# Both LayerNorm normalisations moved from the vector engine to the scalar engine, with precomputed shift terms

A Trainium2 kernel in raw Bass, reviewed for correctness before it was run.

## The reference

~~~python
import numpy as np
import jax
import jax.numpy as jnp
def _softmax(x, axis=-1):
    return jax.nn.softmax(x, axis=axis)
def _gelu(x):
    return jax.nn.gelu(x, approximate=True)
def _silu(x):
    return jax.nn.silu(x)
def _sigmoid(x):
    return jax.nn.sigmoid(x)
def _layernorm(x, axis=-1, eps=1e-05):
    m = jnp.mean(x, axis=axis, keepdims=True)
    v = jnp.var(x, axis=axis, keepdims=True)
    return (x - m) / jnp.sqrt(v + eps)
def _scatter_add(tgt, idx, src, axis=0):
    return tgt.at[idx].add(src)
def _segment_sum(src, seg, n):
    return jax.ops.segment_sum(src, seg, n)
kernel_name = 'mk_xattn_ffn_d1_seqx_r8_f3c8b1'
def setup_inputs(seed: int=0):
    np.random.seed(seed)
    _w = jnp.asarray
    def _rec_inputs():
        import jax
        import jax.numpy as jnp
        _rk = jax.random.key(seed)
        x = -0.0002928 + 1 * jax.random.normal(jax.random.fold_in(_rk, 1), (64, 64, 256), jnp.float32)
        _lenS = 64 - jax.random.randint(jax.random.fold_in(_rk, 7), (64,), 0, max(1, 64 // 4) + 1, jnp.int32)
        _lenS2 = 64 - jax.random.randint(jax.random.fold_in(_rk, 8), (64,), 0, max(1, 64 // 4) + 1, jnp.int32)
        _ctx_2048P = jax.random.normal(jax.random.fold_in(_rk, 11), (64, 16, 256), jnp.float32)
        _ctx_2048c = jax.random.dirichlet(jax.random.fold_in(_rk, 511), 0.3 * jnp.ones((16,), jnp.float32), (64, 64))
        _ctx_2048t = jnp.einsum('bsk,bkd->bsd', _ctx_2048c, _ctx_2048P)
        _ctx_2048t = _ctx_2048t * jax.lax.rsqrt(jnp.mean(jnp.square(_ctx_2048t)) + 1e-12) * 0.953939
        ctx_2048 = -1.39393e-06 + 0.999914 * (_ctx_2048t + 0.3 * jax.random.normal(jax.random.fold_in(_rk, 611), (64, 64, 256), jnp.float32))
        return (x, ctx_2048)
    x, ctx_2048 = _rec_inputs()
    def _L0_xattn_setup():
        import math
        import jax, jax.numpy as jnp
        import numpy as np
        N_HEADS = 8
        CHANNELS = 64
        K_CH = CHANNELS // N_HEADS
        THETA = 10000.0
        def _rope_freqs(length, dim):
            inv_freq = 1.0 / THETA ** (jnp.arange(0, dim, 2, dtype=jnp.float32) / dim)
            f = jnp.arange(length, dtype=jnp.float32)[:, None] * inv_freq[None, :]
            return jnp.concatenate([f, f], axis=-1)
        def _apply_rotary(pos, t):
            half = t.shape[-1] // 2
            rot = jnp.concatenate([-t[..., half:], t[..., :half]], axis=-1)
            return t * jnp.cos(pos) + rot * jnp.sin(pos)
        def _proj(inp, W, b):
            return jnp.einsum('oc,bct->bot', W, inp) + b[None, :, None]
        key = jax.random.key(seed)
        ks = jax.random.split(key, 10)
        B, C, T = (4, CHANNELS, 256)
        bound = math.sqrt(6.0 / (C + C))
        def w(k):
            return jax.random.uniform(k, (C, C), jnp.float32, -bound, bound)
        return {'x': jax.random.normal(ks[0], (B, C, T), jnp.float32), 'c': jax.random.normal(ks[1], (B, C, T), jnp.float32), 'Wq': w(ks[2]), 'bq': jnp.zeros((C,), jnp.float32), 'Wk': w(ks[3]), 'bk': jnp.zeros((C,), jnp.float32), 'Wv': w(ks[4]), 'bv': jnp.zeros((C,), jnp.float32), 'Wo': w(ks[5]), 'bo': jnp.zeros((C,), jnp.float32)}
    _L0_xattn_all = _L0_xattn_setup()
    _L0_xattn_in = {k: v for k, v in _L0_xattn_all.items() if k in ('Wq', 'bq', 'Wk', 'bk', 'Wv', 'bv', 'Wo', 'bo')}
    del _L0_xattn_all
    def _L0_ffn_setup():
        import jax, jax.numpy as jnp
        import numpy as np
        TOPK = 2
        NORM_TOPK = True
        SCALE = 1.0
        EPS = 1e-09
        key = jax.random.key(seed)
        ks = jax.random.split(key, 9)
        h, i, E = (256, 128, 16)
        std = 0.02
        return {'x': jax.random.normal(ks[0], (1, 256, h), jnp.float32), 'Wr': jax.random.normal(ks[1], (E, h), jnp.float32) * std, 'bias': jnp.zeros((E,), jnp.float32), 'Wg': jax.random.normal(ks[2], (E, h, i), jnp.float32) * std, 'Wu': jax.random.normal(ks[3], (E, h, i), jnp.float32) * std, 'Wd': jax.random.normal(ks[4], (E, i, h), jnp.float32) * std, 'sWg': jax.random.normal(ks[5], (h, i), jnp.float32) * std, 'sWu': jax.random.normal(ks[6], (h, i), jnp.float32) * std, 'sWd': jax.random.normal(ks[7], (i, h), jnp.float32) * std}
    _L0_ffn_all = _L0_ffn_setup()
    _L0_ffn_in = {k: v for k, v in _L0_ffn_all.items() if k in ('Wr', 'bias', 'Wg', 'Wu', 'Wd', 'sWg', 'sWu', 'sWd')}
    del _L0_ffn_all
    return {'x': x, 'ctx_2048': ctx_2048, 'L0_xattn_Wq': _L0_xattn_in['Wq'], 'L0_xattn_bq': _L0_xattn_in['bq'], 'L0_xattn_Wk': _L0_xattn_in['Wk'], 'L0_xattn_bk': _L0_xattn_in['bk'], 'L0_xattn_Wv': _L0_xattn_in['Wv'], 'L0_xattn_bv': _L0_xattn_in['bv'], 'L0_xattn_Wo': _L0_xattn_in['Wo'], 'L0_xattn_bo': _L0_xattn_in['bo'], 'L0_ffn_Wr': _L0_ffn_in['Wr'], 'L0_ffn_bias': _L0_ffn_in['bias'], 'L0_ffn_Wg': _L0_ffn_in['Wg'], 'L0_ffn_Wu': _L0_ffn_in['Wu'], 'L0_ffn_Wd': _L0_ffn_in['Wd'], 'L0_ffn_sWg': _L0_ffn_in['sWg'], 'L0_ffn_sWu': _L0_ffn_in['sWu'], 'L0_ffn_sWd': _L0_ffn_in['sWd']}
def reference(x, ctx_2048, L0_xattn_Wq, L0_xattn_bq, L0_xattn_Wk, L0_xattn_bk, L0_xattn_Wv, L0_xattn_bv, L0_xattn_Wo, L0_xattn_bo, L0_ffn_Wr, L0_ffn_bias, L0_ffn_Wg, L0_ffn_Wu, L0_ffn_Wd, L0_ffn_sWg, L0_ffn_sWu, L0_ffn_sWd):
    import jax
    import jax.numpy as jnp
    def _L0_xattn_ref(x, c, Wq, bq, Wk, bk, Wv, bv, Wo, bo):
        import math
        import jax, jax.numpy as jnp
        import numpy as np
        N_HEADS = 8
        CHANNELS = 64
        K_CH = CHANNELS // N_HEADS
        THETA = 10000.0
        def _rope_freqs(length, dim):
            inv_freq = 1.0 / THETA ** (jnp.arange(0, dim, 2, dtype=jnp.float32) / dim)
            f = jnp.arange(length, dtype=jnp.float32)[:, None] * inv_freq[None, :]
            return jnp.concatenate([f, f], axis=-1)
        def _apply_rotary(pos, t):
            half = t.shape[-1] // 2
            rot = jnp.concatenate([-t[..., half:], t[..., :half]], axis=-1)
            return t * jnp.cos(pos) + rot * jnp.sin(pos)
        def _proj(inp, W, b):
            return jnp.einsum('oc,bct->bot', W, inp) + b[None, :, None]
        b, _, t_t = x.shape
        t_s = c.shape[2]
        q_emb = _rope_freqs(t_t, K_CH)
        k_emb = _rope_freqs(t_s, K_CH)
        def split_heads(t):
            return t.reshape(b, N_HEADS, K_CH, t.shape[2]).transpose(0, 1, 3, 2)
        q = split_heads(_proj(x, Wq, bq))
        k = split_heads(_proj(c, Wk, bk))
        v = split_heads(_proj(c, Wv, bv))
        q = _apply_rotary(q_emb, q)
        k = _apply_rotary(k_emb, k)
        scores = jnp.einsum('bhtc,bhsc->bhts', q, k) / math.sqrt(K_CH)
        p_attn = jax.nn.softmax(scores, axis=-1)
        out = jnp.einsum('bhts,bhsc->bhtc', p_attn, v)
        out = out.transpose(0, 1, 3, 2).reshape(b, N_HEADS * K_CH, t_t)
        return _proj(out, Wo, bo)
    def _L0_ffn_ref(x, Wr, bias, Wg, Wu, Wd, sWg, sWu, sWd):
        import jax, jax.numpy as jnp
        import numpy as np
        TOPK = 2
        NORM_TOPK = True
        SCALE = 1.0
        EPS = 1e-09
        b, s, h = x.shape
        E = Wr.shape[0]
        xt = x.reshape(b * s, h)
        logits = xt @ Wr.T + bias
        probs = jax.nn.softmax(logits, axis=-1)
        topk_val, topk_idx = jax.lax.top_k(probs, TOPK)
        if NORM_TOPK:
            w = topk_val / (jnp.sum(topk_val, axis=-1, keepdims=True) + EPS)
        else:
            w = topk_val
        w = w * SCALE
        g = jnp.einsum('th,ehi->tei', xt, Wg)
        u = jnp.einsum('th,ehi->tei', xt, Wu)
        y = jnp.einsum('tei,eih->teh', jax.nn.silu(g) * u, Wd)
        oh = jax.nn.one_hot(topk_idx, E, dtype=x.dtype)
        routed = jnp.einsum('tke,tk,teh->th', oh, w, y)
        shared = jax.nn.silu(xt @ sWg) * (xt @ sWu) @ sWd
        return (routed + shared).reshape(b, s, h)
    x = x + _L0_xattn_ref(_layernorm(x, axis=-1), ctx_2048, L0_xattn_Wq, L0_xattn_bq, L0_xattn_Wk, L0_xattn_bk, L0_xattn_Wv, L0_xattn_bv, L0_xattn_Wo, L0_xattn_bo)
    x = x + _L0_ffn_ref(_layernorm(x, axis=-1), L0_ffn_Wr, L0_ffn_bias, L0_ffn_Wg, L0_ffn_Wu, L0_ffn_Wd, L0_ffn_sWg, L0_ffn_sWu, L0_ffn_sWd)
    return x
_drawn_inputs = setup_inputs
def setup_inputs(seed=0):
    import zlib
    import numpy as np
    out = dict(_drawn_inputs(seed))
    spreads = {'L0_xattn_bq': (0.0, 0.1),
     'L0_xattn_bk': (0.0, 0.676),
     'L0_xattn_bv': (0.0, 0.389),
     'L0_xattn_bo': (0.0, 0.333),
     'L0_ffn_bias': (0.0, 0.8)}
    factors = {'L0_ffn_Wr': 7.57,
     'L0_ffn_Wg': 7.009,
     'L0_ffn_Wu': 6.93,
     'L0_ffn_Wd': 6.93,
     'L0_ffn_sWg': 5.048,
     'L0_ffn_sWu': 4.928,
     'L0_ffn_sWd': 4.959}
    for name, (base, spread) in spreads.items():
        noise = np.random.default_rng([zlib.crc32(name.encode()), seed]).standard_normal(out[name].shape)
        drawn = base * np.exp(spread * noise) if base else spread * noise
        out[name] = jnp.asarray(drawn.astype(out[name].dtype))
    for name, factor in factors.items():
        out[name] = (out[name] * factor).astype(out[name].dtype)
    return out
~~~

## The kernel before

This version passed the check below.

Parts that the change does not touch are left out, as marked.

~~~python
from contextlib import ExitStack
import concourse.bass as bass
from concourse import mybir
ALU = mybir.AluOpType
ACT = mybir.ActivationFunctionType
AX = mybir.AxisListType
F32 = mybir.dt.float32
BF16 = mybir.dt.bfloat16
I32 = mybir.dt.int32
class Step:
    def __init__(self, r, i=None, turn=4):
        self.r, self.i, self.turn = r, i, turn
    def batch(self, off=0):
        return self.r + off if self.i is None else self.turn * self.i + (self.r + off)
    def pair(self, off=0):
        h = (self.r + off) // 2
        return h if self.i is None else self.turn // 2 * self.i + h
    def mod(self, n, off=0):
        return (self.r + off) % n
    def odd_pair(self, off=0):
        return (self.r + off) // 2 % 2
    def value(self, per_batch, add):
        v = per_batch * self.r + add
        return v if self.i is None else (self.turn * per_batch) * self.i + v
    def pairs(self, off, per=1, add=0):
        v = per * ((self.r + off) // 2) + add
        return v if self.i is None else (self.turn // 2 * per) * self.i + v
    def turns(self, off, n, per, add=0):
        v = per * ((self.r + off) // n) + add
        return v if self.i is None else (self.turn // n * per) * self.i + v
    def has(self, off, n=64):
        return self.i is not None or 0 <= self.r + off < n
def wait(eng, sem, value, most=None):
    if isinstance(value, int):
        if most is not None:
            value = min(value, most)
        if value <= 0:
            return
    eng.wait_ge(sem, value)
def xattn_moe(nc, x, ctx_in, w6, bias6, rope, ident_in, w_router, b_router, w_gu, w_down, shared_gu, shared_down, counts, below, out):
    NB, C, T = 64, 64, 256
    P = 128
    H, D = 8, 8
    NP = NB // 2
    PARTS = 3
    KR = PARTS * PARTS * D
    MROW = 96
    SCALE = float(D) ** -0.5
    EPS = 1e-5
    E, I = 16, 128
    TT = NP
    NS = 80
    ROW = T + 4
    BIG = 1024.0
    slots = nc.dram_tensor("slots", (NS * P, ROW), F32, kind="Internal").ap()
    results = nc.dram_tensor("results", (2 * TT * P, T), F32, kind="Internal").ap()
    SLOTS = PARTS + 2 * PARTS - 1
    scratch = nc.dram_tensor("parts", (NB, SLOTS, C, T), BF16, kind="Internal").ap()
    with ExitStack() as stack:
        def sb(name, shape, dt=F32):
            return stack.enter_context(nc.sbuf_tensor(name, shape, dt))
        def psum(name):
            return stack.enter_context(nc.psum_tensor(name, [P, 512], F32))
        def sem(name):
            return stack.enter_context(nc.semaphore(name))
        X = sb("X", [P, NP, T])
        ctx_kv = sb("ctx_kv", [P, 4, T])
        ctx_k, ctx_v = ctx_kv[:, 0:2], ctx_kv[:, 2:4]
        w = sb("w", [P, 6, P])
        bias = sb("bias", [P, 6])
        beff = sb("beff", [P, 1])
        tab = sb("tab", [P, 2, T])
        ident = sb("ident", [P, P])
        ident_b = sb("ident_b", [P, P], BF16)
        eps = sb("eps", [P, 1])
        st1 = sb("st1", [P, 2, 6])
        mv1 = sb("mv1", [P, NP, 2])
        std1 = sb("std1", [P, NP])
        rstd1 = sb("rstd1", [P, NP])
        xn = sb("xn", [P, 2, T])
        work = sb("work", [P, 4, 2, T])
        rc, rs, qk, rest = [work[:, i] for i in range(4)]
        parts_sb = sb("parts_sb", [P, 2 * 2 * PARTS * T], BF16)
        parts = parts_sb[:].rearrange("p (n s k t) -> p n s k t", n=2, s=2, k=PARTS)
        QK = sb("QK", [P, 8, H, T], BF16)
        Q = [QK[:, i] for i in range(4)]
        K = [QK[:, 4 + i] for i in range(4)]
        M = sb("M", [P, 2, 2 * H])
        Mb = sb("Mb", [P, 2, 2, 2 * H], BF16)
        Mt = sb("Mt", [4 * H, 2, P], BF16)
        wide = sb("wide", [P, 8 * ROW])
        V = [wide[:, 1024 * i:1024 * i + 1024].rearrange("p (s b h e) -> p s b h e", s=2, b=2, h=H) for i in range(2)]
        Pr = [sb(f"Pr{i}", [P, 2 * T]) for i in range(H)]
        O = sb("O", [P, 2 * T])
        rden = sb("rden", [P, 16])
        On = [sb(f"On{i}", [P, 2, P]) for i in range(2)]
        OT = sb("OT", [P, T])
        st2 = sb("st2", [P, 6])
        mv2 = sb("mv2", [P, 2, 2])
        vv = sb("vv", [P, 2, 4])
        newton = sb("newton", [P, 2])
        rows = sb("rows", [P, TT, ROW])
        xT_sb = sb("xT_sb", [P, 2 * T + 4])
        xTs = [xT_sb[:, T * i:T * i + T].rearrange("p (c n) -> p c n", c=2) for i in range(2)]
        blank = xT_sb[:, T:T + ROW]
        xs = sb("xs", [P, T])
        wr = sb("wr", [P, 2, E])
        wgu = sb("wgu", [P, E, 2, 2 * I])
        wd = sb("wd", [P, E, T])
        late = parts_sb[:].bitcast(F32)
        sgu = late[:, 0:512].rearrange("p (c i) -> p c i", c=2)
        sd = late[:, 512:768]
        cnt = late[:, 768:1152]
        low = late[:, 1152:1408].rearrange("p (a n) -> p a n", a=2)
        br = sb("br", [P, E])
        LG = sb("LG", [P, TT * E])
# ... lines 117 to 141 left out
        S_BANK = ((0, 1, 2, 0, 1, 2, 0, 1), (2, 0, 1, 2, 0, 1, 2, 1))
        taken = S_BANK[0] + S_BANK[1]
        S_BACK = [[next(d for d in range(1, 9) if taken[H * m + k - d] == taken[H * m + k]) for k in range(H)]
                  for m in range(2)]
        s_x = [sem(f"s_xin{g}") for g in range(8)]
        s_w = sem("s_w")
        s_zero = sem("s_zero")
        s_wd = sem("s_wd")
        s_ck = [sem(f"s_ck{i}") for i in range(2)]
        s_cv = [sem(f"s_cv{i}") for i in range(2)]
        s_ptw = [sem(f"s_ptw{i}") for i in range(4)]
        s_stk = [sem(f"s_stk{i}") for i in range(4)]
        s_mr = [sem(f"s_mr{i}") for i in range(2)]
        s_st1 = sem("s_st1")
        s_mv1 = sem("s_mv1")
        s_std1 = sem("s_std1")
        s_rstd1 = sem("s_rstd1")
        s_xn = sem("s_xn")
        s_proj = sem("s_proj")
        s_vp = sem("s_vp")
        s_rope = sem("s_rope")
        s_qk = sem("s_qk")
        s_p1 = sem("s_p1")
        s_r1 = sem("s_r1")
        s_p2 = sem("s_p2")
        s_pt = sem("s_pt")
        s_S = sem("s_S")
        s_red = sem("s_red")
        s_hi = sem("s_hi")
        s_msp = sem("s_msp")
        s_TM = sem("s_TM")
        s_tme = sem("s_tme")
        s_ST = sem("s_ST")
# ... lines 175 to 186 left out
        s_guess = sem("s_guess")
        s_nw = sem("s_nw")
        s_vv = sem("s_vv")
        s_sh2 = sem("s_sh2")
# ... lines 191 to 197 left out
        s_id = sem("s_id")
        s_xs = sem("s_xs")
        s_xcp = sem("s_xcp")
        s_xt = sem("s_xt")
        s_xte = sem("s_xte")
        s_lg = sem("s_lg")
# ... lines 204 to 229 left out
        FIRST, LAST = -8, 69
        LOOP = (8, 56)
# ... lines 232 to 239 left out
        def implied(eng, at, sem_, value):
            if at.i is None:
                wait(eng, sem_, value)
        def apart(eng):
            eng.wait_ge(s_w, 48)
        block = stack.enter_context(nc.Block())
        @block.sync
        def _(sp):
            for g in range(2):
                sp.dma_start(X[:, 4 * g:4 * g + 4, :],
                             x.rearrange("(n p) t -> p n t", p=P)[:, 4 * g:4 * g + 4, :]).then_inc(s_x[g], 16)
            sp.dma_start(bias[:], bias6).then_inc(s_w, 16)
            sp.dma_start(tab[:], rope).then_inc(s_w, 16)
            sp.dma_start(ident[:], ident_in).then_inc(s_w, 16)
# ... lines 254 to 262 left out
            def known(index):
                if not isinstance(index, int):
                    sp.compute_val(index)
                return index
            def load(dst, sems, at, off, pair):
                p = at.odd_pair(off)
                sp.dma_start(dst[:, p:p + 1, :].rearrange("p a t -> p (a t)"),
# ... lines 270 to 280 left out
            def late_weights():
                for n in range(4):
                    sp.wait_ge(s_ptw[n], (32, 64)[n % 2] * NP // 2)
                sp.dma_start(sgu, shared_gu.rearrange("(c p) i -> p c i", p=P)).then_inc(s_wx, 16)
                for dst, src in ((sd, shared_down), (cnt, counts), (low, below)):
# ... lines 286 to 290 left out
            def step(at):
# ... lines 292 to 305 left out
                if at.has(3):
# ... lines 307 to 314 left out
                    for dst, slot, turn in ((Q[c], 0, 0), (K[c], PARTS, C * T)):
                        g = src[slot:slot + 1]
                        rows = [[turn, PARTS], [H * T, PARTS * D], [1, H * T]]
                        sp.dma_start(dst[0:KR].rearrange("r h t -> r (h t)"),
                                     bass.AP(tensor=g.tensor, offset=g.offset, ap=rows)).then_inc(s_stk[c], 16)
                if at.has(1):
                    alone(s_tme, at.value(1, 2))
# ... lines 322 to 324 left out
                if at.has(5):
# ... lines 326 to 329 left out
                    for half in range(2):
                        to = dst[bass.ds(pair, 1), half:half + 1].rearrange("n b c s t -> (n b c) s t")
                        own = parts[C * half:C * half + C, at.odd_pair(5), qk_]
                        sp.dma_start(to[:, PARTS * qk_:PARTS * qk_ + PARTS], own).then_inc(s_ptw[n], 16)
                        if qk_:
                            sp.dma_start(to[:, 2 * PARTS:SLOTS], own[:, 0:PARTS - 1, :]).then_inc(s_ptw[n], 16)
            steps(sp, step)
            def feed(at):
                if at.has(0, NS):
                    tile, read, sent = known(at.batch()), known(at.value(1, TT - 7)), known(at.turns(-8, 4, 16, 16))
                    if at.i is not None or at.r >= 8:
                        alone(s_t, read)
                    alone(s_put[at.mod(4)], sent)
                    sp.dma_start(xg[:, at.mod(8), :],
                                 slots.rearrange("(n p) t -> n p t", p=P)[bass.ds(tile, 1)]
                                 .rearrange("n p t -> (n p) t")).then_inc(s_xg[at.mod(8)], 16)
            sp.wait_ge(s_second, 16 * TT)
# ... lines 347 to 351 left out
            def gather(at):
                if at.has(0, TT // 4):
# ... lines 354 to 356 left out
                    for k in range(2):
                        sp.dma_start(pair_in[:, m, k], res[:, bass.ds(g, 1), k].rearrange("p g n t -> p (g n) t")).then_inc(s_y[m], 16)
                if at.has(-1, TT // 4):
                    g, m = known(at.batch(-1)), at.mod(2, -1)
                    made = known(at.value(1, 0))
                    alone(s_comb, made)
                    sp.dma_start(out.rearrange("(g n p) t -> p g n t", n=4, p=P)[:, bass.ds(g, 1)].rearrange("p g n t -> p (g n) t"),
                                 X[:, bass.ds(4 * g, 4), :]).then_inc(s_o[m], 16)
            steps(sp, gather, 0, (2, 8), 9, 2)
            for i in range(2):
                sp.wait_ge(s_o[i], 16 * 4)
        @block.gpsimd
        def _(pool):
            pieces = [(w[:], 0.0)]
            for i in range(4):
                pieces += [(Q[i][64:P], 0.0), (K[i][64:MROW], 0.0), (K[i][MROW:P], -1.0)]
            for i in range(2):
                pieces += [(V[i][:, :, :, :, 0:8], 0.0), (V[i][:, :, :, :, 9:32], 0.0), (V[i][:, :, :, :, 8:9], 1.0)]
            nc.gpsimd.memset(blank, 0.0).then_inc(s_blank, 1)
            pool.wait_ge(s_blank, 1)
            nc.gpsimd.iota(xT_sb[:, 2 * T:2 * T + 1].bitcast(mybir.dt.int32), pattern=[[0, 1]], base=2 * TT * P,
                           channel_multiplier=1).then_inc(s_blank, 1)
            pool.wait_ge(s_blank, 2)
            for n, (piece, fill) in enumerate(pieces):
                wait(pool, s_zero, n)
                nc.gpsimd.memset(piece, fill).then_inc(s_zero, 1)
            def step(at):
                if at.has(6):
                    p, h = at.odd_pair(6), at.mod(2)
                    wait(pool, s_rope, at.value(1, 7))
                    wait(pool, s_pt, at.value(1, 5))
                    nc.gpsimd.tensor_tensor(qk[:, h], rc[:, h], rs[:, h], ALU.add).then_inc(s_qk, 1)
                    wait(pool, s_ptw[at.mod(4, 6)], at.turns(6, 4, 64 if h else 32))
                    nc.gpsimd.tensor_tensor(parts[:, p, h, 0, :], rc[:, h], rs[:, h], ALU.add).then_inc(s_p1, 1)
                    wait(pool, s_p1, at.value(1, 7))
                    nc.gpsimd.tensor_tensor(rest[:, h], qk[:, h], parts[:, p, h, 0, :], ALU.subtract).then_inc(s_r1, 1)
                    nc.gpsimd.tensor_tensor(parts[:, p, h, 1, :], qk[:, h], parts[:, p, h, 0, :],
                                            ALU.subtract).then_inc(s_p2, 1)
                    wait(pool, s_p2, at.value(1, 7))
                    nc.gpsimd.tensor_tensor(parts[:, p, h, 2, :], rest[:, h], parts[:, p, h, 1, :],
                                            ALU.subtract).then_inc(s_pt, 1)
                if at.r % 2 == 1 and at.has(-3):
                    p = at.odd_pair(-3)
                    half, y, t = vv[:, p, 1:2], vv[:, p, 3:4], newton[:, 0:1]
                    wait(pool, s_guess, at.pairs(-3, add=1))
                    n = 0
                    for _ in range(3):
                        for dst, a, b, op in ((t, y, y, ALU.mult), (t, t, half, ALU.mult),
                                              (t, newton[:, 1:2], t, ALU.subtract), (y, y, t, ALU.mult)):
                            wait(pool, s_nw, at.pairs(-3, 12, n))
                            nc.gpsimd.tensor_tensor(dst, a, b, op).then_inc(s_nw, 1)
                            n += 1
            steps(pool, step)
            ids = rows[:, :, T:T + 1].bitcast(mybir.dt.int32)
            nc.gpsimd.iota(ids, pattern=[[P, TT], [0, 1]], base=0, channel_multiplier=1).then_inc(s_id, 1)
            nc.gpsimd.memset(rows[:, :, T + 1:ROW], 0.0).then_inc(s_id, 1)
            pool.wait_ge(s_slot, 1)
            pool.wait_ge(s_id, 2)
            pool.wait_ge(s_fill, 16 * 8)
            def scatter(k, half, done):
                for n in range(TT // 2 * half, TT // 2 * (half + 1)):
                    pool.indirect_dma_start(
                        out=slots, out_offset=bass.IndirectOffsetOnAxis(ap=slot[:, k, n:n + 1], axis=0),
                        in_=rows[:, n, :], in_offset=None).then_inc(done, 16)
            for half in range(2):
                scatter(0, half, s_first[half])
            for half in range(2):
                pool.wait_ge(s_first[half], 16 * TT // 2)
                nc.gpsimd.iota(ids[:, TT // 2 * half:TT // 2 * (half + 1)], pattern=[[P, TT // 2], [0, 1]],
                               base=TT * P + TT // 2 * P * half, channel_multiplier=1).then_inc(s_id, 1)
                pool.wait_ge(s_id, 3 + half)
                scatter(1, half, s_second)
            def put(at):
                if at.has(-4, NS):
                    if at.i is not None:
                        pool.compute_val(at.value(1, TT - 3))
                    apart(pool)
                    wait(pool, s_ye, at.value(1, TT - 3))
                    pool.indirect_dma_start(
                        out=results, out_offset=bass.IndirectOffsetOnAxis(
                            ap=xg[:, at.mod(8, -4), T:T + 1].bitcast(mybir.dt.int32), axis=0),
                        in_=ys[:, at.mod(4), :], in_offset=None,
                        bounds_check=2 * TT * P - 1, oob_is_err=False).then_inc(s_put[at.mod(4)], 16)
            steps(pool, put, 0, (8, 80), NS + 4, 8)
        @block.scalar
        def _(act):
            act.wait_ge(s_mv1, 4)
            act.wait_ge(s_w, 48)
            act.wait_ge(s_beff, 1)
            nc.scalar.activation(std1[:, 0:4], mv1[:, 0:4, 1], ACT.Sqrt, bias=eps[:, 0:1]).then_inc(s_std1, 1)
            act.wait_ge(s_mv1, NP)
            nc.scalar.activation(std1[:, 4:NP], mv1[:, 4:NP, 1], ACT.Sqrt, bias=eps[:, 0:1]).then_inc(s_std1, 1)
            def step(at):
                for k in range(H):
                    if at.has(0):
                        wait(act, s_ST, at.value(8, k + 1))
                        if k % 4 == 0:
                            wait(act, s_PV, at.value(2, -1 + k // 4))
                        nc.scalar.activation(Pr[k][:], bank_st[k % 2][:], ACT.Exp, scale=SCALE).then_inc(s_exp, 1)
                    if k == 2 and at.has(1):
                        m = at.mod(2, 1)
                        wait(act, s_TM, at.value(1, 2))
                        wait(act, s_mr[m], at.turns(1, 2, 16))
                        nc.scalar.activation(Mt[:, m, :], bank_a[:].bitcast(BF16)[0:4 * H, 0:P], ACT.Copy).then_inc(s_tme, 1)
                    if k == 2 and at.has(-1):
                        wait(act, s_PV, at.value(2, 0))
                        wait(act, s_T1, at.value(1, -1))
                        nc.scalar.activation(O[:], bank_o[:], ACT.Copy).then_inc(s_Oe, 1)
                    if k == 0 and at.r % 2 == 1 and at.has(1):
                        wait(act, s_vp, at.pairs(1, add=1))
                        wait(act, s_PV, at.pairs(1, 4, -4))
                        nc.scalar.activation(
                            V[at.odd_pair(1)][:].rearrange("p s b h e -> p (s b h) e")[:, :, 0:D],
                            bank_a[:].rearrange("p (g e) -> p g e", e=D)[:, 0:32, :], ACT.Copy).then_inc(s_Ve, 1)
                    if k == 7 and at.r % 2 == 0 and at.has(-2):
# ... lines 472 to 474 left out
                    if k == 3 and at.r % 2 == 1 and at.has(-5):
                        wait(act, s_xs, at.pairs(-5, add=1))
                        apart(act)
                        nc.scalar.activation(rows[:, bass.ds(at.pair(-5), 1), 0:T].rearrange("p a t -> p (a t)"),
                                             xs[:], ACT.Copy).then_inc(s_xcp, 1)
                    if k == 0 and at.r % 2 == 0 and at.has(-6):
                        wait(act, s_xt, at.pairs(-6, add=1))
                        wait(act, s_lg, at.pairs(-6))
                        nc.scalar.activation(xTs[0][:], bank_b[:, 0:2 * P].rearrange("p (c n) -> p c n", c=2),
# ... lines 484 to 504 left out
            def shared(at):
                tile(at, TT, 0)
                if at.has(1, TT):
                    wait(act, s_t, at.value(1, 0))
                    apart(act)
                    nc.scalar.activation(xn[:, at.mod(2, 1), :], rows[:, bass.ds(at.batch(1), 1), 0:T]
                                         .rearrange("p a t -> p (a t)"), ACT.Copy).then_inc(s_in, 1)
            act.wait_ge(s_xcp, NP)
            act.wait_ge(s_fill, 16 * 8)
            steps(act, shared, -1, (6, 30), TT + 3, 2)
            steps(act, lambda at: tile(at, NS, TT), 0, (8, 80), NS + 3, 8)
        @block.vector
        def _(dve):
            nc.vector.memset(eps[:], EPS)
            nc.vector.memset(newton[:, 1:2], 1.5)
            dve.wait_ge(s_w, 48)
            nc.vector.tensor_copy(ident_b[:], ident[:]).then_inc(s_bo, 1)
            dve.wait_ge(s_bo, 2)
            nc.vector.tensor_tensor(beff[:], bank_a[:, 0:1], bias[:, 4:5], ALU.add).then_inc(s_beff, 1)
            def stats(p):
                if p >= 2:
                    dve.wait_ge(s_mv1, p - 1)
                nc.vector.bn_stats(st1[:, p % 2, :], X[:, p, :]).then_inc(s_st1, 1)
                dve.wait_ge(s_st1, p + 1)
                nc.vector.bn_aggr(mv1[:, p, :], st1[:, p % 2, :]).then_inc(s_mv1, 1)
            dve.wait_ge(s_x[0], 16)
            for p in range(4):
                stats(p)
            dve.wait_ge(s_std1, 1)
            nc.vector.reciprocal(rstd1[:, 0:4], std1[:, 0:4]).then_inc(s_rstd1, 1)
            def rest_of_stats():
                for p in range(4, NP):
                    if p % 4 == 0:
                        dve.wait_ge(s_x[p // 4], 16)
                    stats(p)
                dve.wait_ge(s_std1, 2)
                nc.vector.reciprocal(rstd1[:, 4:NP], std1[:, 4:NP]).then_inc(s_rstd1, 1)
            def step(at):
                for k in range(H):
                    if at.r % 2 == 1 and at.has(-3) and k == 2:
                        wait(dve, s_x2, at.pairs(-3, add=1))
                    if at.r % 2 == 1 and at.has(-3) and k == 3:
                        wait(dve, s_st2, at.pairs(-3, add=1))
                    if at.has(2):
                        c = at.mod(2)
                        wait(dve, s_S, at.value(8, 16 + k + 1))
                        if k == 0:
                            wait(dve, s_msp, at.value(1, 1))
                        nc.vector.tensor_reduce(M[:, c, 2 * k:2 * k + 2],
                                                bank_s[S_BANK[c][k]][:].rearrange("p (a s) -> p a s", a=2),
                                                AX.X, ALU.max).then_inc(s_red, 1)
                    if k == 0 and at.has(1):
                        c = at.mod(2, 1)
                        wait(dve, s_red, at.value(8, 16))
                        wait(dve, s_TM, at.value(1, 0))
                        nc.vector.tensor_copy(Mb[:, c, 0, :], M[:, c, :]).then_inc(s_hi, 1)
                        wait(dve, s_hi, at.value(1, 2))
                        nc.vector.tensor_tensor(Mb[:, c, 1, :], M[:, c, :], Mb[:, c, 0, :],
                                                ALU.subtract).then_inc(s_msp, 1)
                    if k == 1 and at.r % 2 == 0 and at.has(6):
                        p = at.odd_pair(6)
                        pair = at.pair(6)
                        dve.wait_ge(s_rstd1, 1 if at.i is None and pair < 4 else 2)
                        wait(dve, s_proj, at.value(1, 3))
                        nc.vector.tensor_scalar(
                            xn[:, p, :], X[:, bass.ds(pair, 1), :].rearrange("p a t -> p (a t)"),
                            mv1[:, bass.ds(pair, 1), 0:1].rearrange("p a t -> p (a t)"),
                            rstd1[:, bass.ds(pair, 1)], ALU.subtract, ALU.mult).then_inc(s_xn, 1)
                    if k == 1 and at.r % 2 == 1 and at.has(-3):
                        pair = at.pair(-3)
                        xp = X[:, bass.ds(pair, 1), :].rearrange("p a t -> p (a t)")
                        wait(dve, s_WO, at.pairs(-3, add=1))
                        nc.vector.scalar_tensor_tensor(xp, bank_b[:, 0:T], beff[:, 0:1], xp,
                                                       ALU.add, ALU.add).then_inc(s_x2, 1)
                    if k == 2 and at.r % 2 == 1 and at.has(-3):
                        nc.vector.bn_stats(st2[:], X[:, bass.ds(at.pair(-3), 1), :]
                                           .rearrange("p a t -> p (a t)")).then_inc(s_st2, 1)
                    if at.r % 2 == 1 and at.has(-3):
                        p = at.odd_pair(-3)
                        v = vv[:, p]
                        if k == 3:
                            nc.vector.bn_aggr(mv2[:, p, :], st2[:]).then_inc(s_mv2, 1)
                        if k == 4:
                            wait(dve, s_mv2, at.pairs(-3, add=1))
                            nc.vector.tensor_scalar(v[:, 0:1], mv2[:, p, 1:2], EPS, None, ALU.add).then_inc(s_vv, 1)
                        if k == 5:
                            wait(dve, s_vv, at.pairs(-3, add=1))
                            nc.vector.tensor_scalar(v[:, 1:2], v[:, 0:1], 0.5, None, ALU.mult)
                            nc.vector.tensor_scalar(v[:, 2:3].bitcast(I32), v[:, 0:1].bitcast(I32), 1, None,
                                                    ALU.logical_shift_right).then_inc(s_sh2, 1)
                        if k == 6:
                            wait(dve, s_sh2, at.pairs(-3, add=1))
                            nc.vector.tensor_scalar(v[:, 3:4].bitcast(I32), v[:, 2:3].bitcast(I32), -1.0,
                                                    float(0x5F3759DF), ALU.mult, ALU.add).then_inc(s_guess, 1)
                    if k == 6 and at.r % 2 == 0 and at.has(-4):
                        p = at.odd_pair(-4)
                        wait(dve, s_nw, at.pairs(-4, 12, 12))
                        wait(dve, s_xt, at.pairs(-4))
                        wait(dve, s_xcp, at.pairs(-4))
                        apart(dve)
                        nc.vector.tensor_scalar(xs[:], X[:, bass.ds(at.pair(-4), 1), :].rearrange("p a t -> p (a t)"),
                                                mv2[:, p, 0:1], vv[:, p, 3:4], ALU.subtract, ALU.mult).then_inc(s_xs, 1)
                    if k == 2 and at.r % 2 == 0 and at.has(-6):
                        if at.i is None and at.r == 6:
                            dve.wait_ge(s_wr, 32)
                        wait(dve, s_lg, at.pairs(-6, add=1))
                        apart(dve)
                        nc.vector.tensor_tensor(LG[:, bass.ds(E * at.pair(-6), E)], bank_b[:, 0:E],
                                                br[:], ALU.add).then_inc(s_lge, 1)
                    if k == 4 and at.has(6):
                        h = at.mod(2)
                        wait(dve, s_proj, at.value(1, 7))
                        wait(dve, s_p1, at.value(1, 5))
                        nc.vector.scalar_tensor_tensor(rc[:, h, :], bank_b[:, 0:T], bias[:, 2 * h:2 * h + 1],
                                                       tab[:, 0, :], ALU.add, ALU.mult)
                        nc.vector.scalar_tensor_tensor(rs[:, h, :], bank_b[:, T:2 * T], bias[:, 2 * h + 1:2 * h + 2],
                                                       tab[:, 1, :], ALU.add, ALU.mult).then_inc(s_rope, 1)
                    if k == 5 and at.has(-1):
                        o = bank_a[:].rearrange("p (g e) -> p g e", e=32)
                        wait(dve, s_T1, at.value(1, 0))
                        wait(dve, s_On, at.value(1, -1))
                        nc.vector.reciprocal(rden[:], o[:, :, D]).then_inc(s_rc, 1)
                        wait(dve, s_rc, at.value(1, 0))
                        half = at.mod(2, -1)
                        if half == 0:
                            wait(dve, s_BT, at.pairs(-1, add=-1))
                        nc.vector.tensor_tensor(
                            On[at.odd_pair(-1)][:, :, C * half:C * half + C].rearrange("p a (h e) -> p a h e", e=D),
                            o[:, :, 0:D].rearrange("p (a h) e -> p a h e", a=2),
                            rden[:].rearrange("p (a h o) -> p a h o", a=2, o=1).to_broadcast([P, 2, H, D]),
                            ALU.mult).then_inc(s_On, 1)
                if at.i is None and at.r == -4:
                    rest_of_stats()
            steps(dve, step)
# ... lines 639 to 652 left out
            for k, oh in enumerate((OH0, OH1)):
                logits = LG if k == 0 else PA
                then(nc.vector.tensor_reduce(m1[:, k, :], by_expert(logits), AX.X, ALU.max))
                then(nc.vector.tensor_tensor(by_expert(GE), by_expert(logits), over_experts(m1[:, k, :]), ALU.is_ge))
                then(nc.vector.tensor_tensor(by_expert(PB), by_expert(GE), number, ALU.mult))
                then(nc.vector.tensor_reduce(ix[:, k, :], by_expert(PB), AX.X, ALU.min))
                then(nc.vector.tensor_tensor(by_expert(oh), number, over_experts(ix[:, k, :]), ALU.is_equal))
                if k == 0:
                    then(nc.vector.scalar_tensor_tensor(PA[:], OH0[:], -3e38, LG[:], ALU.mult, ALU.add))
            nc.vector.tensor_tensor(MM[:], OH0[:], OH1[:], ALU.add).then_inc(s_mm, 1)
            nc.vector.tensor_tensor(prob[:, 1, :], m1[:, 1, :], m1[:, 0, :], ALU.subtract)
            nc.vector.tensor_tensor(by_expert(PB), by_expert(LG), over_experts(m1[:, 0, :]), ALU.subtract).then_inc(s_ex, 1)
            dve.wait_ge(s_pos, 1)
            then(nc.vector.memset(PA[:, 0:E], 0.0))
# ... lines 667 to 679 left out
            then(nc.vector.tensor_tensor(b[:, 0:E * E].rearrange("p (e f) -> p e f", e=E), upto,
                                         nt[:, 1, :].rearrange("p (o f) -> p o f", o=1).to_broadcast([P, E, E]), ALU.mult))
            then(nc.vector.tensor_reduce(nt[:, 2, :], b[:, 0:E * E].rearrange("p (e f) -> p e f", e=E), AX.X, ALU.add))
            then(nc.vector.tensor_tensor(nt[:, 3, :], nt[:, 2, :], nt[:, 1, :], ALU.subtract))
# ... lines 684 to 705 left out
            def product(at, n, base):
                if at.has(-1, n):
                    implied(dve, at, s_h, at.value(1, base - 2))
                    wait(dve, s_si, at.value(1, base))
                    nc.vector.tensor_tensor(ar[at.mod(2, -1)][:], sg[:, at.mod(2, -1), 0:I],
                                            up_bank[at.mod(2, -1)][:, I:2 * I], ALU.mult).then_inc(s_a, 1)
            def shared(at):
                product(at, TT, 0)
# ... lines 714 to 744 left out
        def _(pe):
            pe.wait_ge(s_wd, 32)
            pe.wait_ge(s_w, 48)
            nc.tensor.matmul(bank_a[:, 0:1], w[:, 5, :], bias[:, 5:6], start=True, stop=True).then_inc(s_bo, 1)
            pe.wait_ge(s_beff, 1)
            def held(at, bank, main):
# ... lines 751 to 777 left out
            def step(at):
                even = at.r % 2 == 0
                for k in range(H):
                    if at.has(2):
                        c = at.mod(4, 2)
                        if k == 0:
                            v = 32 * ((at.r + 2) // 4 + 1)
                            wait(pe, s_stk[c], v if at.i is None else 32 * at.i + v)
                        wait(pe, s_red, at.value(8, 16 + k + 1 - S_BACK[at.mod(2)][k]))
                        for t in range(2):
# ... lines 788 to 791 left out
                    if k == 4 and at.has(6):
                        p = at.odd_pair(6)
                        if even:
                            wait(pe, s_xn, at.pairs(6, add=1))
                            held(at, bank_b, (s_lge, at.pairs(-6, add=1), NP))
                        else:
# ... lines 798 to 800 left out
                        for r in range(2):
                            last = nc.tensor.matmul(bank_b[:, T * r:T * r + T], w[:, r if even else 2 + r, :],
                                                    source[:, p, :], start=True, stop=True)
                        last.then_inc(s_proj, 1)
                    if at.has(0):
                        c = at.mod(4)
                        if k == 0:
                            m = at.mod(2)
                            v = 16 * (at.r // 2 + 1)
                            wait(pe, s_mr[m], v if at.i is None else 32 * at.i + v)
                        wait(pe, s_exp, at.value(8, k - 1))
                        for s in range(2):
# ... lines 813 to 864 left out
                    if not even and k == 7 and at.has(-5):
                        wait(pe, s_xs, at.pairs(-5, add=1))
                        held(at, bank_b, (s_rope, at.value(1, 7), NB))
                        if at.i is None:
                            wait(pe, s_x2, at.pairs(-3, add=1), NP)
                        for c in range(2):
                            last = nc.tensor.transpose(bank_b[:, P * c:P * c + P], xs[:, P * c:P * c + P], ident[:])
                        last.then_inc(s_xt, 1)
            pe.wait_ge(s_bo, 2)
            pe.wait_ge(s_zero, 19)
            steps(pe, step)
            pe.wait_ge(s_lge, NP)
            pe.wait_ge(s_x2, NP)
            pe.wait_ge(s_On, NB)
            pe.wait_ge(s_BTe, NP)
            pe.wait_ge(s_red, H * NB)
            pe.wait_ge(s_exp, H * NB)
# ... lines 882 to 944 left out
def kernel(**inputs):
# ... lines 946 to 948 left out
    H, D, T = 8, 8, 256
# ... lines 950 to 960 left out
    ang = np.arange(T, dtype=np.float32)[None, :] * np.tile(freq, 2)[:, None]
    sign = np.where(np.arange(D) < D // 2, -1.0, 1.0).astype(np.float32)[:, None]
    one = np.stack([np.cos(ang), np.sin(ang) * sign], axis=1).astype(np.float32)
    rope = np.tile(np.repeat(one, H, axis=0), (2, 1, 1))
    arrays = {"x_dram": x, "ctx_dram": ctx, "w6": np.ascontiguousarray(w6),
              "bias6": np.ascontiguousarray(np.tile(b6, (2, 1))), "rope": np.ascontiguousarray(rope),
              "ident_dram": np.eye(128, dtype=np.float32)}
    m = {n: np.asarray(inputs["L0_ffn_" + n]) for n in ("Wr", "bias", "Wg", "Wu", "Wd", "sWg", "sWu", "sWd")}
    E, P = 16, 128
# ... lines 970 to 972 left out
    arrays |= {
        "w_router": np.ascontiguousarray(m["Wr"].T), "b_router": np.tile(m["bias"][None], (P, 1)),
        "w_gu": np.concatenate([m["Wg"], m["Wu"]], axis=2), "w_down": np.ascontiguousarray(m["Wd"]),
        "s_gu": np.concatenate([m["sWg"], m["sWu"]], axis=1), "s_down": np.ascontiguousarray(m["sWd"]),
        "counts": np.tile(counts, (P, 1)), "below": below,
    }
    nc = bacc.Bacc("TRN2", target_bir_lowering=False, num_devices=1)
    args = [nc.dram_tensor(n, a.shape, mybir.dt.from_np(a.dtype), kind="ExternalInput").ap() for n, a in arrays.items()]
    out = nc.dram_tensor("out", (4096, T), F32, kind="ExternalOutput").ap()
# ... lines 982 to 985 left out
~~~

## The change

The change takes the two full-width normalise passes, the one that makes `xn` and the one that makes `xs`, off the busy vector engine. Each becomes a single scalar-engine `ACT.Identity` activation with a per-partition scale (the reciprocal standard deviation) and bias (minus mean times that scale). For the first norm the bias comes from a vector operation into the new `shift1`. For the second, two extra Pool operations after the Newton iterations leave it in `vv[:, p, 0:1]`.

~~~diff
--- before.py
+++ after.py
@@ -76,8 +76,9 @@
         st1 = sb("st1", [P, 2, 6])
         mv1 = sb("mv1", [P, NP, 2])
         std1 = sb("std1", [P, NP])
         rstd1 = sb("rstd1", [P, NP])
+        shift1 = sb("shift1", [P, NP])
         xn = sb("xn", [P, 2, T])
         work = sb("work", [P, 4, 2, T])
         rc, rs, qk, rest = [work[:, i] for i in range(4)]
         parts_sb = sb("parts_sb", [P, 2 * 2 * PARTS * T], BF16)
@@ -97,9 +98,9 @@
         OT = sb("OT", [P, T])
         st2 = sb("st2", [P, 6])
         mv2 = sb("mv2", [P, 2, 2])
         vv = sb("vv", [P, 2, 4])
-        newton = sb("newton", [P, 2])
+        newton = sb("newton", [P, 3])
         rows = sb("rows", [P, TT, ROW])
         xT_sb = sb("xT_sb", [P, 2 * T + 4])
         xTs = [xT_sb[:, T * i:T * i + T].rearrange("p (c n) -> p c n", c=2) for i in range(2)]
         blank = xT_sb[:, T:T + ROW]
@@ -155,8 +156,9 @@
         s_st1 = sem("s_st1")
         s_mv1 = sem("s_mv1")
         s_std1 = sem("s_std1")
         s_rstd1 = sem("s_rstd1")
+        s_rc1 = sem("s_rc1")
         s_xn = sem("s_xn")
         s_proj = sem("s_proj")
         s_vp = sem("s_vp")
         s_rope = sem("s_rope")
@@ -402,11 +404,15 @@
                     n = 0
                     for _ in range(3):
                         for dst, a, b, op in ((t, y, y, ALU.mult), (t, t, half, ALU.mult),
                                               (t, newton[:, 1:2], t, ALU.subtract), (y, y, t, ALU.mult)):
-                            wait(pool, s_nw, at.pairs(-3, 12, n))
+                            wait(pool, s_nw, at.pairs(-3, 14, n))
                             nc.gpsimd.tensor_tensor(dst, a, b, op).then_inc(s_nw, 1)
                             n += 1
+                    wait(pool, s_nw, at.pairs(-3, 14, n))
+                    nc.gpsimd.tensor_tensor(t, mv2[:, p, 0:1], y, ALU.mult).then_inc(s_nw, 1)
+                    wait(pool, s_nw, at.pairs(-3, 14, n + 1))
+                    nc.gpsimd.tensor_tensor(vv[:, p, 0:1], newton[:, 2:3], t, ALU.subtract).then_inc(s_nw, 1)
             steps(pool, step)
             ids = rows[:, :, T:T + 1].bitcast(mybir.dt.int32)
             nc.gpsimd.iota(ids, pattern=[[P, TT], [0, 1]], base=0, channel_multiplier=1).then_inc(s_id, 1)
             nc.gpsimd.memset(rows[:, :, T + 1:ROW], 0.0).then_inc(s_id, 1)
@@ -452,8 +458,23 @@
                         wait(act, s_ST, at.value(8, k + 1))
                         if k % 4 == 0:
                             wait(act, s_PV, at.value(2, -1 + k // 4))
                         nc.scalar.activation(Pr[k][:], bank_st[k % 2][:], ACT.Exp, scale=SCALE).then_inc(s_exp, 1)
+                    if k == 1 and at.r % 2 == 0 and at.has(6):
+                        p, pair = at.odd_pair(6), at.pair(6)
+                        act.wait_ge(s_rstd1, 1 if at.i is None and pair < 4 else 2)
+                        wait(act, s_proj, at.value(1, 3))
+                        apart(act)
+                        nc.scalar.activation(xn[:, p, :], X[:, bass.ds(pair, 1), :].rearrange("p a t -> p (a t)"),
+                                             ACT.Identity, scale=rstd1[:, bass.ds(pair, 1)],
+                                             bias=shift1[:, bass.ds(pair, 1)]).then_inc(s_xn, 1)
+                    if k == 5 and at.r % 2 == 0 and at.has(-4):
+                        p = at.odd_pair(-4)
+                        wait(act, s_nw, at.pairs(-4, 14, 14))
+                        wait(act, s_xt, at.pairs(-4))
+                        apart(act)
+                        nc.scalar.activation(xs[:], X[:, bass.ds(at.pair(-4), 1), :].rearrange("p a t -> p (a t)"),
+                                             ACT.Identity, scale=vv[:, p, 3:4], bias=vv[:, p, 0:1]).then_inc(s_xs, 1)
                     if k == 2 and at.has(1):
                         m = at.mod(2, 1)
                         wait(act, s_TM, at.value(1, 2))
                         wait(act, s_mr[m], at.turns(1, 2, 16))
@@ -516,8 +537,9 @@
         @block.vector
         def _(dve):
             nc.vector.memset(eps[:], EPS)
             nc.vector.memset(newton[:, 1:2], 1.5)
+            nc.vector.memset(newton[:, 2:3], 0.0)
             dve.wait_ge(s_w, 48)
             nc.vector.tensor_copy(ident_b[:], ident[:]).then_inc(s_bo, 1)
             dve.wait_ge(s_bo, 2)
             nc.vector.tensor_tensor(beff[:], bank_a[:, 0:1], bias[:, 4:5], ALU.add).then_inc(s_beff, 1)
@@ -526,20 +548,25 @@
                     dve.wait_ge(s_mv1, p - 1)
                 nc.vector.bn_stats(st1[:, p % 2, :], X[:, p, :]).then_inc(s_st1, 1)
                 dve.wait_ge(s_st1, p + 1)
                 nc.vector.bn_aggr(mv1[:, p, :], st1[:, p % 2, :]).then_inc(s_mv1, 1)
+            def scales(a, b):
+                nc.vector.reciprocal(rstd1[:, a:b], std1[:, a:b]).then_inc(s_rc1, 1)
+                dve.wait_ge(s_rc1, 1 if a == 0 else 2)
+                nc.vector.scalar_tensor_tensor(shift1[:, a:b], mv1[:, a:b, 0], -1.0, rstd1[:, a:b],
+                                               ALU.mult, ALU.mult).then_inc(s_rstd1, 1)
             dve.wait_ge(s_x[0], 16)
             for p in range(4):
                 stats(p)
             dve.wait_ge(s_std1, 1)
-            nc.vector.reciprocal(rstd1[:, 0:4], std1[:, 0:4]).then_inc(s_rstd1, 1)
+            scales(0, 4)
             def rest_of_stats():
                 for p in range(4, NP):
                     if p % 4 == 0:
                         dve.wait_ge(s_x[p // 4], 16)
                     stats(p)
                 dve.wait_ge(s_std1, 2)
-                nc.vector.reciprocal(rstd1[:, 4:NP], std1[:, 4:NP]).then_inc(s_rstd1, 1)
+                scales(4, NP)
             def step(at):
                 for k in range(H):
                     if at.r % 2 == 1 and at.has(-3) and k == 2:
                         wait(dve, s_x2, at.pairs(-3, add=1))
@@ -560,17 +587,8 @@
                         nc.vector.tensor_copy(Mb[:, c, 0, :], M[:, c, :]).then_inc(s_hi, 1)
                         wait(dve, s_hi, at.value(1, 2))
                         nc.vector.tensor_tensor(Mb[:, c, 1, :], M[:, c, :], Mb[:, c, 0, :],
                                                 ALU.subtract).then_inc(s_msp, 1)
-                    if k == 1 and at.r % 2 == 0 and at.has(6):
-                        p = at.odd_pair(6)
-                        pair = at.pair(6)
-                        dve.wait_ge(s_rstd1, 1 if at.i is None and pair < 4 else 2)
-                        wait(dve, s_proj, at.value(1, 3))
-                        nc.vector.tensor_scalar(
-                            xn[:, p, :], X[:, bass.ds(pair, 1), :].rearrange("p a t -> p (a t)"),
-                            mv1[:, bass.ds(pair, 1), 0:1].rearrange("p a t -> p (a t)"),
-                            rstd1[:, bass.ds(pair, 1)], ALU.subtract, ALU.mult).then_inc(s_xn, 1)
                     if k == 1 and at.r % 2 == 1 and at.has(-3):
                         pair = at.pair(-3)
                         xp = X[:, bass.ds(pair, 1), :].rearrange("p a t -> p (a t)")
                         wait(dve, s_WO, at.pairs(-3, add=1))
@@ -595,16 +613,8 @@
                         if k == 6:
                             wait(dve, s_sh2, at.pairs(-3, add=1))
                             nc.vector.tensor_scalar(v[:, 3:4].bitcast(I32), v[:, 2:3].bitcast(I32), -1.0,
                                                     float(0x5F3759DF), ALU.mult, ALU.add).then_inc(s_guess, 1)
-                    if k == 6 and at.r % 2 == 0 and at.has(-4):
-                        p = at.odd_pair(-4)
-                        wait(dve, s_nw, at.pairs(-4, 12, 12))
-                        wait(dve, s_xt, at.pairs(-4))
-                        wait(dve, s_xcp, at.pairs(-4))
-                        apart(dve)
-                        nc.vector.tensor_scalar(xs[:], X[:, bass.ds(at.pair(-4), 1), :].rearrange("p a t -> p (a t)"),
-                                                mv2[:, p, 0:1], vv[:, p, 3:4], ALU.subtract, ALU.mult).then_inc(s_xs, 1)
                     if k == 2 and at.r % 2 == 0 and at.has(-6):
                         if at.i is None and at.r == 6:
                             dve.wait_ge(s_wr, 32)
                         wait(dve, s_lg, at.pairs(-6, add=1))
~~~

## The check

The check is the build for the chip, then a run in the instruction-level simulator with its race detector on. The run must end, and the outputs must be finite and agree with the reference within bounds. The ways it can end:

A. it passes
B. a data race: two accesses to the same memory (SBUF, PSUM or DRAM) that nothing orders, a PSUM bank conflict among them
C. a semaphore race: a wait that different increments can meet, or an increment or clear that is not ordered with a wait and can change what the wait sees
D. deadlock or hang: instructions wait on each other for ever, whether the build finds the cycle, the simulator stops, or the run times out
E. NaN or inf turns up in an output or on the way
F. wrong values: finite, but they differ from the reference by more than the check allows
G. a read of memory that was never written or still holds another tile's data, or an access out of bounds
H. the build refuses the kernel: no space, an operand or instruction that the hardware rules do not allow, or a check of the builder such as low-precision accumulation
I. the chip stops the program with an error

## The review, before the run

**Start-up order of `xn` (least trust).** The producer of `s_xn` is now the scalar engine, inside its `step`. The first increment comes at r = -6, where `at.has(6)` first holds. Before it enters its steps, the scalar stream still runs `act.wait_ge(s_mv1, NP)` and the second `Sqrt`. That wait needs `s_mv1` = 32.

Only `stats` raises `s_mv1`. The vector engine calls it four times up front, then 28 times in `rest_of_stats()`. That function runs only `if at.i is None and at.r == -4`, at the end of vector step -4.

The vector engine must therefore get through steps -6 and -5 and all of step -4's k loop first:
- At r = -6, k = 4 it executes `wait(dve, s_proj, at.value(1, 7))`, which is `s_proj >= 1`. The value is a positive integer, so `wait` does not skip it.
- The first `s_proj` increment is PE's projection at r = -6, k = 4. That is guarded by `wait(pe, s_xn, at.pairs(6, add=1))`, which is `s_xn >= 1`.
- `s_xn` is now raised only by the scalar engine, which is parked at `s_mv1 >= 32` while the count is 4.

So the cycle is ACT on `s_mv1`, DVE on `s_proj`, PE on `s_xn`, and back to ACT. No other shown line increments any of the three. In the old version the vector engine wrote `xn` itself at r = -6 and -4. The scalar engine's early block was harmless, because its first step work came at r = -1 (`at.has(1)`). The diff moves neither `act.wait_ge(s_mv1, NP)` nor `rest_of_stats`.

**Steady-state `xn`.** The slot is `odd_pair(6)`. The wait `s_proj >= r+3` covers the PE read four steps earlier in the same slot. ACT produces at k = 1 and PE consumes at k = 4 of the same step. Of the exponentials, PE's score matmuls before that need only earlier ones, so these make no cycle there.

**`shift1`.** `scales` waits on `s_rc1` (1, then 2) between the reciprocal and its reader. `s_rstd1` moves to the second operation, so the scalar engine's wait covers both `rstd1` and `shift1`. `mv1` is complete through `s_std1`.

**Newton counts.** There are 12 + 2 = 14 increments per pair. The waits use `14*pair + n`, with n = 0..11, then 12 and 13. The consumer waits `at.pairs(-4, 14, 14)`. These agree.

**`vv` and `mv2` reuse.** Pool writes `vv[:, p, 0:1]` after `s_guess`, which follows the vector reads behind `s_sh2`. Two pairs later the vector engine overwrites `vv` and `mv2`. It first waits on `s_WO`, and PE issues that matmul after the transpose that waited on `s_xs` for the older pair. That chain covers the scalar reads and Pool's read of `mv2`. The exact `s_WO` position is in omitted lines, but `On` readiness puts it after that transpose.

**`xs` reuse.** `s_xt` is still waited for the PE reader. The dropped `s_xcp` wait is covered because the row copy is an earlier instruction on the same scalar queue.

**Initialisation.** `newton[:, 2:3]` is set to zero by an early vector memset, long before Pool's read behind `s_guess`.

**Numerics.** `x*rstd - mean*rstd` is safe for data with mean near zero. The Trainium skill, "ScalarE: Activation LUTs", gives `func(scale*in + bias)` as one fused multiply-add and accepts per-partition pointers for both, so the form is legal.

**Space.** The visible SBUF tensors sum to about 206 KiB per partition, against the roughly 208 KiB that the Trainium skill's "SBUF — State Buffer" page gives as usable. `shift1` and the wider `newton` add 132 bytes. Some allocations are omitted, so a small risk of a build refusal remains.

Chances: A 2%, B 2%, C 1%, D 90%, E 0.5%, F 1%, G 0.5%, H 3%, I 0%.

Forecast: D

## The result

The version deadlocked.

~~~text
DeadlockException: Deadlock detected!
simulate(): machine quiescent with 28 timeline(s) still parked — deadlock:
  core 0 I-1650: parked on SemWait { wait: SyncWait { sync_type: semaphore, id: 126, ant_name: Some("s_mv1"), wait_mode: sem_ge_imm, wait_value: Some(32), wait_reg: None }, receive_overhead_ns: 8 }
  core 0 I-1652: parked on DeviceAcquire { device: Engine { engine: Activation, component: WAIT_STAGE }, role: OTHER, parts: DeviceParts { mask: 65535, mode: 0 } }
  core 0 I-2810: parked on SemWait { wait: SyncWait { sync_type: semaphore, id: 131, ant_name: Some("s_proj"), wait_mode: sem_ge_imm, wait_value: Some(1), wait_reg: None }, receive_overhead_ns: 7 }
  core 0 I-2811: parked on DeviceAcquire { device: Engine { engine: DVE, component: WAIT_STAGE }, role: OTHER, parts: DeviceParts { mask: 65535, mode: 0 } }
  core 0 I-2813: parked on DeviceAcquire { device: Engine { engine: DVE, component: WAIT_STAGE }, role: OTHER, parts: DeviceParts { mask: 65535, mode: 0 } }
  core 0 I-2814: parked on DeviceAcquire { device: Engine { engine: DVE, component: WAIT_STAGE }, role: OTHER, parts: DeviceParts { mask: 65535, mode: 0 } }
  core 0 I-2816: parked on DeviceAcquire { device: Engine { engine: DVE, component: WAIT_STAGE }, role: OTHER, parts: DeviceParts { mask: 65535, mode: 0 } }
  core 0 I-4408: parked on DeviceAcquire { device: Engine { engine: PE, component: WAIT_STAGE }, role: OTHER, parts: DeviceParts { mask: 65535, mode: 0 } }
  core 0 I-4408: parked on SemWait { wait: SyncWait { sync_type: semaphore, id: 130, ant_name: Some("s_xn"), wait_mode: sem_ge_imm, wait_value: Some(1), wait_reg: None }, receive_overhead_ns: 29 }
  core 0 I-4409: parked on DeviceAcquire { device: Engine { engine: PE, component: WAIT_STAGE }, role: OTHER, parts: DeviceParts { mask: 65535, mode: 0 } }
  core 0 I-4411: parked on DeviceAcquire { device: Engine { engine: PE, component: WAIT_STAGE }, role: OTHER, parts: DeviceParts { mask: 65535, mode: 0 } }
  core 0 I-70: parked on SemWait { wait: SyncWait { sync_type: semaphore, id: 138, ant_name: Some("s_pt"), wait_mode: sem_ge_imm, wait_value: Some(1), wait_reg: None }, receive_overhead_ns: 0 }
  core 0 I-760: parked on SemWait { wait: SyncWait { sync_type: semaphore, id: 133, ant_name: Some("s_rope"), wait_mode: sem_ge_imm, wait_value: Some(1), wait_reg: None }, receive_overhead_ns: 35 }
  core 0 I-761: parked on DeviceAcquire { device: Engine { engine: Pool, component: WAIT_STAGE }, role: OTHER, parts: DeviceParts { mask: 65535, mode: 0 } }
[cut]
~~~

## The repair

A later version passed the same check. Against the failing version:

~~~diff
--- before.py
+++ after.py
@@ -444,39 +444,41 @@
                         in_=ys[:, at.mod(4), :], in_offset=None,
                         bounds_check=2 * TT * P - 1, oob_is_err=False).then_inc(s_put[at.mod(4)], 16)
             steps(pool, put, 0, (8, 80), NS + 4, 8)
         @block.scalar
         def _(act):
             act.wait_ge(s_mv1, 4)
             act.wait_ge(s_w, 48)
             act.wait_ge(s_beff, 1)
             nc.scalar.activation(std1[:, 0:4], mv1[:, 0:4, 1], ACT.Sqrt, bias=eps[:, 0:1]).then_inc(s_std1, 1)
-            act.wait_ge(s_mv1, NP)
-            nc.scalar.activation(std1[:, 4:NP], mv1[:, 4:NP, 1], ACT.Sqrt, bias=eps[:, 0:1]).then_inc(s_std1, 1)
             def step(at):
+                if at.i is None and at.r == -3:
+                    act.wait_ge(s_mv1, NP)
+                    nc.scalar.activation(std1[:, 4:NP], mv1[:, 4:NP, 1], ACT.Sqrt, bias=eps[:, 0:1]).then_inc(s_std1, 1)
                 for k in range(H):
                     if at.has(0):
                         wait(act, s_ST, at.value(8, k + 1))
                         if k % 4 == 0:
                             wait(act, s_PV, at.value(2, -1 + k // 4))
                         nc.scalar.activation(Pr[k][:], bank_st[k % 2][:], ACT.Exp, scale=SCALE).then_inc(s_exp, 1)
                     if k == 1 and at.r % 2 == 0 and at.has(6):
                         p, pair = at.odd_pair(6), at.pair(6)
                         act.wait_ge(s_rstd1, 1 if at.i is None and pair < 4 else 2)
                         wait(act, s_proj, at.value(1, 3))
                         apart(act)
                         nc.scalar.activation(xn[:, p, :], X[:, bass.ds(pair, 1), :].rearrange("p a t -> p (a t)"),
                                              ACT.Identity, scale=rstd1[:, bass.ds(pair, 1)],
                                              bias=shift1[:, bass.ds(pair, 1)]).then_inc(s_xn, 1)
                     if k == 5 and at.r % 2 == 0 and at.has(-4):
                         p = at.odd_pair(-4)
                         wait(act, s_nw, at.pairs(-4, 14, 14))
                         wait(act, s_xt, at.pairs(-4))
+                        wait(act, s_xcp, at.pairs(-4))
                         apart(act)
                         nc.scalar.activation(xs[:], X[:, bass.ds(at.pair(-4), 1), :].rearrange("p a t -> p (a t)"),
                                              ACT.Identity, scale=vv[:, p, 3:4], bias=vv[:, p, 0:1]).then_inc(s_xs, 1)
                     if k == 2 and at.has(1):
                         m = at.mod(2, 1)
                         wait(act, s_TM, at.value(1, 2))
                         wait(act, s_mr[m], at.turns(1, 2, 16))
                         nc.scalar.activation(Mt[:, m, :], bank_a[:].bitcast(BF16)[0:4 * H, 0:P], ACT.Copy).then_inc(s_tme, 1)
                     if k == 2 and at.has(-1):
~~~

## Which parts matter

Each of these was run through the same check:

- only the part of the repair at lines 453 to 456 (from `act.wait_ge(s_mv1, NP)`) of the failing version: failed with a data race ("RaceCondition: Single-core race (core 0) / WRITE(xs) without proper synchronization with prior op READ(xs) which is Activation instruction #830, but this WRITE is only synchronized with Activation instructions through #829. / Prior Instruction I-2476 : ACT Activation wait:S[s_w]>=48 out=[dt.float32@rows_set+7800:[[8320, 128], [1, 256]]] in=[dt.float32@xs_set:[[256, 128], [1, 256]], 0, 1, 0] func=ActivationFunctionType.Copy  update:S[s_xcp]++1")
- only the part of the repair at lines 474 to 474 (from `apart(act)`) of the failing version: deadlocked, as before

## Why

**Fault 1, the deadlock.** The change made the scalar engine the producer of `xn` but left that engine's start-up block where it was. Three streams then wait in a ring. FIRST is -8 and `at.has(6)` first holds at r = -6.

- Scalar: `act.wait_ge(s_mv1, NP)`, which needs 32, stands before all its steps. Its first `xn` activation, which raises `s_xn`, comes later, at r = -6, k == 1.
- PE: `wait(pe, s_xn, at.pairs(6, add=1))` at r = -6, k == 4 asks for (-6+6)//2 + 1 = 1. The projection that raises `s_proj` follows it.
- Vector: at r = -6, k == 4, `wait(dve, s_proj, at.value(1, 7))` asks for -6 + 7 = 1. `rest_of_stats()`, which takes `s_mv1` from 4 to 32, comes later, at the end of step -4.

So the scalar engine waits for vector code that lies behind the `s_proj` wait. The vector engine waits for PE code that lies behind the `s_xn` wait. PE waits for scalar code that lies behind the `s_mv1` wait.

The message shows these three: `s_mv1` with 32, `s_proj` with 1, `s_xn` with 1. The parked `s_rope` and `s_pt` waits are downstream, since Pool needs the rotary products that the vector engine makes after its `s_proj` wait.

The old version escaped because the vector engine wrote `xn` itself at k == 1 of step -6, ahead of its own k == 4 wait.

**Repair of fault 1.** The `s_mv1` wait and the second `Sqrt` move into the scalar `step` at r == -3. By then the scalar engine has issued `xn` for pair 0 (r = -6) and pair 1 (r = -4), and both need only `s_rstd1` >= 1. The vector engine needs `s_proj` >= 3 at r = -4, and PE's r = -4 projection needs `s_xn` >= 2, so both activations must come first. Pair 4, the first to need `s_rstd1` >= 2, comes at r = 2, after the moved `Sqrt`. By the same count, placing the block at the head of step -4 would deadlock again (not run). The move is a real cure of the cycle.

**Fault 2, hidden behind the first.** With only that move, the run fails with a race: the `xs` write is not ordered after the row copy's read of `xs`. The change had dropped `wait(…, s_xcp, at.pairs(-4))` when `xs` moved to the scalar engine. Reader and writer now sit on one queue, and the checker does not take queue order as completion.

The reported copy writes at `rows_set+7800`, and 7800 / 260 is row 30, so it is the copy of pair 30, at r = 65. The only later `xs` write by this activation is pair 31, at r = 66.

There `s_xt` >= 31 shows only that PE transposed pair 30, which needs `s_xs`, not the copy. In earlier steps the `s_exp`/`s_ST` exchange seems to order the two by way of PE; `at.has(0)` ends that at r = 64. That explanation for the late report is an inference.

The restored `s_xcp` wait asks for 31 at r = 66, which is met once pair 30 has been copied. It orders the pair explicitly.

**What decides.** The move alone raced, and the `s_xcp` wait alone deadlocked as before. Both parts are needed, and the repair has no idle lines. `shift1`, `s_rc1` and the count of 14 are unchanged in the version that passed.

The evidence does not settle whether the `xs` race would corrupt data outside the checker.

## On a chip

The deadlock would hang a chip as well: the waits are in the program and the increments that would satisfy them are never reached, which the Trainium skill's "Debugging Trainium Hangs" page lists as a cause of kernel hangs. For the hidden `xs` race nothing shown settles whether a read and a later write on the same scalar queue would really collide.

## The review in hindsight

The forecast was right. The deciding step was to place `act.wait_ge(s_mv1, NP)` before the scalar engine's steps and `rest_of_stats()` at the end of vector step -4, and then evaluate the waits at r = -6. Both `s_proj` and `s_xn` came out as 1, a positive integer that `wait` does not skip. The tool reported exactly those values.

There is one real flaw. The review closed `xs` reuse with "The dropped `s_xcp` wait is covered because the row copy is an earlier instruction on the same scalar queue." That assumed issue order implies completion. The part-run with only the deadlock repaired failed on precisely this read and write.

The code gave warning. This kernel waits on semaphores between dependent operations of a single engine, for example `dve.wait_ge(s_rc1, 1 if a == 0 else 2)` between the reciprocal and its reader, and `wait(pool, s_nw, …)` between Pool operations. Tracing the last trips would also have shown it: at r = 66 the remaining waits in the block of the `xs` write are `s_nw`, `s_xt` and the fixed `s_w` wait of `apart(act)`, and none of them depends on the row copy. The chance of 2% for a race was fair only as a first failure, because the deadlock comes sooner.

## What to carry to other kernels

When work moves to another engine, read that engine's whole stream from the top: a start-up wait that was harmless can now stand ahead of a producer which the awaited engine needs. Evaluate the waits at the first trip with real numbers and look for a ring. A semaphore wait does not become redundant because reader and writer now share an engine, so check the last trips too, where other waits that ordered them may have ended. A deadlock can hide a second fault, so check the rest of the change as if the first were repaired.
